# A change to a kernel

A Trainium2 kernel in Tile for eight cores. Each change is traced through the code before it is run; then its result is given, and at the end why.

## The inputs

From the reference program:

~~~python
kernel_name = 'mk_perceiver_d1_seqx_r2_49ff15'
~~~

The reference program's inputs, by name, type and shape, before any split over the cores:

~~~text
x: bfloat16 [1, 512, 512]
ctx_768: bfloat16 [1, 8192, 384]
L0_xattn_Wq: bfloat16 [512, 1024]
L0_xattn_Wk: bfloat16 [384, 1024]
L0_xattn_Wv: bfloat16 [384, 1024]
L0_xattn_Wo: bfloat16 [1024, 512]
L0_xattn_bo: bfloat16 [512]
L0_attn_Wq: bfloat16 [512, 512]
L0_attn_Wk: bfloat16 [512, 512]
L0_attn_Wv: bfloat16 [512, 512]
L0_attn_Wo: bfloat16 [512, 512]
L0_ffn_router_w: bfloat16 [512, 8]
L0_ffn_w_in: bfloat16 [8, 512, 512]
L0_ffn_b_in: bfloat16 [8, 512]
L0_ffn_w_out: bfloat16 [8, 512, 512]
L0_ffn_b_out: bfloat16 [8, 512]
~~~

## The kernel

This version passes the check below. Lines that stand in the diff are not repeated here, as marked.

~~~python
import math
import ml_dtypes
import numpy as np
import concourse.bass as bass
import concourse.tile as tile
from concourse import mybir
BF = mybir.dt.bfloat16
F32 = mybir.dt.float32
ACT = mybir.ActivationFunctionType
ALU = mybir.AluOpType
GROUPS = [list(range(8))]
NC = 8
EPS = 1e-5
BIG = 3.0e38
def input_shard_spec():
    ax = ("core_a", "core_b", "hbm")
    return {
        "x": (None, ax, None),
        "ctx_768": (None, ax, None),
        "L0_attn_Wq": (ax, None),
        "L0_attn_Wk": (ax, None),
        "L0_attn_Wv": (ax, None),
        "L0_attn_Wo": (ax, None),
    }
def _tables():
    bf = ml_dtypes.bfloat16
    cst = np.zeros((128, 272), np.float32)
    cst[:, 0:128] = np.eye(128)
    for r in range(8):
        for xx in range(16):
            cst[16 * r + xx, 128 + xx] = 1.0
    cst[:, 144:272] = 1.0
    inv = (1.0 / 10000.0 ** (np.arange(0, 32, 2, dtype=np.float32) / np.float32(32))).astype(np.float32)
    pos = np.arange(512, dtype=np.float32)
    fr = np.outer(pos, inv).astype(np.float32)
    cos, sin = np.cos(fr), np.sin(fr)
    rope = np.zeros((8, 128, 4, 64), np.float32)
    sc = -1.0 / math.sqrt(32.0)
    for d in range(128):
        j = d % 32
        f = j % 16
        sg = -1.0 if j < 16 else 1.0
        for r in range(8):
            p = slice(64 * r, 64 * r + 64)
            rope[r, d, 0] = cos[p, f]
            rope[r, d, 1] = sg * sin[p, f]
            rope[r, d, 2] = cos[p, f] * sc
            rope[r, d, 3] = sg * sin[p, f] * sc
    mask = np.zeros((8, 128, 4, 8, 16), np.float32)
    t, r, xx = np.meshgrid(np.arange(4), np.arange(8), np.arange(16), indexing="ij")
    tok = 64 * r + 16 * t + xx
    for c in range(8):
        for i in range(128):
            mask[c, i] = np.where(tok > 64 * c + i % 64, BIG, 0.0)
    return cst.astype(bf), rope.reshape(8, 128, 256), mask.reshape(8, 128, 512).astype(bf)
class Kernel:
    def __init__(self, tc, ins, outs):
        self.tc, self.nc, self.ins, self.outs = tc, tc.nc, ins, outs
    def load(self):
        nc, sp, ins = self.nc, self.sp, self.ins
        cst, rope, mask = _tables()
        cst_d = nc.inline_tensor(cst, name="cst_tab")
        rope_d = nc.inline_tensor(rope, name="rope_tab")
        mask_d = nc.inline_tensor(mask, name="mask_tab")
        S, A = nc.sync, nc.scalar
        pid = nc.sync.partition_id()
        self.x0 = sp.tile([64, 512], BF, name="x0")
        S.dma_start(out=self.x0[:], in_=ins["x"][0])
        self.cst = sp.tile([128, 272], BF, name="cst")
        A.dma_start(out=self.cst[:], in_=cst_d[:, :])
        self.ctx = [sp.tile([128, 4, 384], BF, tag="cx", name=f"ctx{i}", bufs=2) for i in range(2)]
        cv = ins["ctx_768"][0].rearrange("(k p) c -> p k c", p=128)
        wqv = ins["L0_xattn_Wq"][:, :].rearrange("(c p) n -> p c n", p=128)
        wkv = ins["L0_xattn_Wk"][:, :].rearrange("(c p) n -> p c n", p=128)
        wvv = ins["L0_xattn_Wv"][:, :].rearrange("(c p) n -> p c n", p=128)
# ... lines 76 to 93 stand in the diff
        self.mask = sp.tile([128, 512], BF, name="mask")
        S.dma_start(out=self.mask[:], in_=mask_d[bass.ds(pid, 1), :, :].rearrange("o p f -> (o p) f"))
        self.wrb = sp.tile([128, 4, 8], BF, name="wrb")
        S.dma_start(out=self.wrb[:], in_=ins["L0_ffn_router_w"][:, :].rearrange("(c p) n -> p c n", p=128))
        self.bin = sp.tile([128, 512], BF, name="bin")
        nc.gpsimd.memset(self.bin[:], 0.0)
        S.dma_start(out=self.bin[0:8, :], in_=ins["L0_ffn_b_in"][:, :])
        self.bout = sp.tile([128, 512], BF, name="bout")
        nc.gpsimd.memset(self.bout[:], 0.0)
        S.dma_start(out=self.bout[0:8, :], in_=ins["L0_ffn_b_out"][:, :])
        self.wo = sp.tile([128, 8, 512], BF, name="wo")
        self.win = [sp.tile([128, 4, 512], BF, name=f"win{e}") for e in range(8)]
        self.wout = [sp.tile([128, 4, 512], BF, name=f"wout{e}") for e in range(6)]
        wov = ins["L0_xattn_Wo"][:, :].rearrange("(c p) n -> p c n", p=128)
        self.bulk = [(self.wo[:, 0:4, :], wov[:, 0:4, :]), (self.wo[:, 4:8, :], wov[:, 4:8, :])]
        self.bulk += [(self.win[e][:], ins["L0_ffn_w_in"][e].rearrange("(c p) n -> p c n", p=128)) for e in range(8)]
        self.bulk += [(self.wout[e][:], ins["L0_ffn_w_out"][e].rearrange("(c p) n -> p c n", p=128)) for e in range(6)]
        self.ident = self.cst[:, 0:128]
        self.sel = self.cst[:, 128:144]
        self.mhalf = sp.tile([128, 1], F32, name="mhalf")
        nc.gpsimd.memset(self.mhalf[:], -0.5)
        self.id32 = sp.tile([64, 64], F32, name="id32")
        nc.gpsimd.tensor_copy(self.id32[:], self.cst[0:64, 0:64])
        self.wr = sp.tile([128, 4, 8], F32, name="wr")
        nc.gpsimd.tensor_copy(self.wr[:], self.wrb[:])
    def late_weights(self):
        w = self.sp.tile([128, 2, 4, 512], BF, tag="wq", name="wout67")
        for e in (6, 7):
            self.wout.append(w[:, e - 6])
            self.bulk.append((w[:, e - 6], self.ins["L0_ffn_w_out"][e].rearrange("(c p) n -> p c n", p=128)))
    def load_bulk(self, behind):
        if not self.bulk:
            return
        dst, src = self.bulk.pop(0)
        d = self.nc.sync.dma_start(out=dst, in_=src)
        self.after(d, behind)
    def after(self, late, early):
        self.tc.add_manual_dep(late.ins, early.ins.name, mybir.DependencyInfo(mybir.DependencyClass.Sync, mybir.DependencyReason.DATA), reason="paced load")
    def wcol(self, w, c, j):
        return w[0][:, c, 128 * j : 128 * j + 128] if j < 2 else w[1][:, c, 128 * j - 256 : 128 * j - 128]
    def kvbank(self, dt=F32):
        return self.pp.tile([128, 512 if dt is F32 else 1024], dt, tag="kv", name="kvb", bufs=1)
    def sbank(self):
# ... lines 137 to 157 stand in the diff
        if fill:
            self.warm(fill)
        ps = self.kvbank(dt)
        ident = self.id32[:] if fp32 else self.ident[0:64, 0:64]
        for c in range(4):
            nc.tensor.transpose(ps[:, 64 * c : 64 * c + 64], xn[:, 128 * c : 128 * c + 128], ident)
        xt = sp.tile([128, 4, 64], BF, name=f"xt{tag}")
        nc.vector.tensor_copy(xt[:].rearrange("p c t -> p (c t)"), ps[:, 0:256])
        if not fp32:
            return xt
        x32 = sp.tile([128, 4, 64], F32, name=f"x32{tag}")
        nc.scalar.copy(x32[:].rearrange("p c t -> p (c t)"), ps[:, 0:256])
# ... lines 170 to 177 stand in the diff
        for h in range(2):
            for d in range(4):
                for c in range(4):
                    nc.tensor.matmul(ps[:, h, 64 * d : 64 * d + 64], lhsT=self.wq[:, c, 512 * h + 128 * d : 512 * h + 128 * d + 128], rhs=xt[:, c, :], start=c == 0, stop=c == 3)
            qm = sp.tile([128, 256], BF, name=f"qm{h}")
            nc.vector.tensor_copy(qm[:], ps[:, h, 0:256])
            qa = sp.tile([128, 8, 256], BF, name=f"qall{h}")
            self.allgather(qa[:], qm[:])
            self.qall.append(qa)
    def ctx_transpose(self):
        nc, sp = self.nc, self.sp
        self.ctxT = [sp.tile([128, 3, 512], BF, name=f"ctxT{i}") for i in range(2)]
        for i in range(2):
            ps = self.sbank()[:].rearrange("p a n -> p (a n)").bitcast(BF)
            for c in range(3):
                for k in range(4):
                    o = 512 * c + 128 * k
                    nc.tensor.transpose(ps[:, o : o + 128], self.ctx[i][:, k, 128 * c : 128 * c + 128], self.ident)
                if c % 2 == 0:
                    nc.vector.tensor_copy(self.ctxT[i][:, c, :], ps[:, 512 * c : 512 * c + 512])
                else:
                    nc.scalar.copy(self.ctxT[i][:, c, :], ps[:, 512 * c : 512 * c + 512])
    def exchange(self, dst, src, **kw):
        tc = self.tc
        with tc.collective(replica_groups=GROUPS, shared_outs=[dst], sems=1) as cc:
            (recv,) = cc.sems
            inc = cc.remote_dma_broadcast_einops(dst, src, remote_sem=recv, **kw)
            cc.wait_inc(recv, inc, acquire=[dst])
    def allgather(self, dst, src):
# ... lines 207 to 239 stand in the diff
        self.V[j, i] = self.sp.tile([128, 4, 2, 65], BF, tag=f"V{i}", name=f"V{i}", bufs=2)
        nc.gpsimd.memset(self.V[j, i][:, :, :, 64:65], 1.0)
        nc.vector.tensor_copy(self.V[j, i][:, :, :, 0:64], ps[:].rearrange("p (k a d) -> p k a d", k=4, a=2))
    def alloc_kv(self):
# ... lines 244 to 250 stand in the diff
        j, hq, kp = u // 8, (u // 4) % 2, u % 4
        s = self.sbank()
        for i in range(2):
            k = 2 * kp + i
            for a in range(2):
                p = slice(64 * a, 64 * a + 64)
                q = self.qall[j // 4][p, :, 64 * (j % 4) + 32 * hq : 64 * (j % 4) + 32 * hq + 32].rearrange("p r (t x) -> p t r x", t=2)
                nc.tensor.matmul(s[:, a, 256 * i : 256 * i + 256], lhsT=self.KT[j, k // 4][p, 128 * (k % 4) : 128 * (k % 4) + 128], rhs=q, start=True, stop=True)
        P = self.sp.tile([128, 2, 512], BF, tag="P", name="P", bufs=4)
        self.exps[u] = nc.scalar.activation(out=P[:], in_=s[:], func=ACT.Exp, scale=0.125)
        self.P[u] = P
    def pv(self, u, cc):
        nc = self.nc
        j, hq, kp = u // 8, (u // 4) % 2, u % 4
        if kp == 0:
            self.O = self.obank()
        P, O = self.P.pop(u), self.O
        for i in range(2):
            k = 2 * kp + i
            for a in range(2):
                for t in range(2):
                    o = 65 * (2 * t + a)
                    nc.tensor.matmul(O[:, o : o + 65], lhsT=P[:, a, 256 * i + 128 * t : 256 * i + 128 * t + 128], rhs=self.V[j, k // 4][:, k % 4, a, :], start=(k == 0 and a == 0 and t == 0), stop=(k == 7), skip_group_check=True)
        if kp == 3:
            if hq == 0:
                self.osb = self.sp.tile([128, 4, 4, 64], BF, tag="osb", name="osb", bufs=2)
            osb = self.osb
            ov = O[:, 0:260].rearrange("p (t a f) -> p t a f", t=2, a=2)
            nc.vector.tensor_copy(osb[:, 2 * hq : 2 * hq + 2, 0:2, :], ov[:, :, :, 0:64])
            nc.vector.tensor_copy(osb[:, 2 * hq : 2 * hq + 2, 2:4, :], ov[:, :, :, 64:65].to_broadcast([128, 2, 2, 64]))
            if hq == 1:
                inc = cc.remote_dma_broadcast_einops(self.recv[j][:], osb[:].rearrange("p t a f -> p t (a f)"), remote_sem=cc.sems[j], rearrange="R (S p) t f -> S (R p) t f")
                cc.wait_inc(cc.sems[j], inc, acquire=[self.recv[j][:]])
    def combine(self, j):
        nc = self.nc
        ps = self.kvbank()
        r = self.recv[j]
        for g in (1, 0):
            for t in range(4):
                nc.tensor.matmul(ps[:, 64 * g + 16 * t : 64 * g + 16 * t + 16], lhsT=r[:, t, 128 * g : 128 * g + 128], rhs=self.sel, start=True, stop=True)
        rinv = self.sp.tile([128, 64], F32, tag="rinv", name="rinv", bufs=2)
        if True:
            cb = self.sp.tile([128, 128], F32, tag="comb", name="comb", bufs=2)
            nc.vector.tensor_copy(cb[:], ps[:, 0:128])
            nc.vector.reciprocal(rinv[:], cb[:, 64:128])
            nc.vector.tensor_tensor(self.OT[j][:], cb[:, 0:64], rinv[:], op=ALU.mult)
# ... lines 297 to 306 stand in the diff
                for s in range(32):
                    j, r = s // 4, s % 4
# ... lines 309 to 443 stand in the diff
        top = sp.tile([64, 8], F32, name="top")
        nc.vector.max(out=top[:], in_=lg[0:64, 0:8])
        nm = sp.tile([64, 1], F32, name="nm")
        nc.vector.tensor_scalar(nm[:], top[:, 0:1], -1.0, None, ALU.mult)
        ex = sp.tile([64, 8], F32, name="ex")
        es = sp.tile([64, 1], F32, name="es")
        nc.scalar.activation(out=ex[:], in_=lg[0:64, 0:8], func=ACT.Exp, bias=nm[:], accum_out=es[:])
        mk = sp.tile([64, 8], F32, name="mk")
        nc.vector.scalar_tensor_tensor(out=mk[:], in0=lg[0:64, 0:8], scalar=top[:, 1:2], in1=ex[:], op0=ALU.is_ge, op1=ALU.mult)
        er = sp.tile([64, 1], F32, name="er")
# ... lines 454 to 502 stand in the diff
        return hh
    def run(self):
        tc = self.tc
        with tc.sbuf_pool(name="sb", bufs=1) as self.sp, tc.psum_pool(name="ps", bufs=1) as self.pp:
            self.load()
            self.alloc_kv()
            self.front()
# ... lines 510 to 516 stand in the diff
~~~

## The check

Each version is built for the chip and then run in the instruction-level simulator with its race detector on. The run must end, and the outputs must be finite and agree with the reference within bounds. A version can fail by a data race, a semaphore race, a deadlock, NaN or inf, wrong values, a read of memory that it has not written, or a refusal by the build. The simulator fills memory that was never written with NaN and refuses most reads of bytes that still belong to an earlier tile. Tile gives a tile its slot at its first write; tiles of one tag take their slots in the order in which the code first writes them, while other ready work may be reordered; a deadlock over slots is found when the kernel is built. The race detector takes semaphore waits and drains, with what follows from them, as order. Queue order serves between TensorE's matmuls and transposes, except in the row-tile case below; on another engine it does not order a compute instruction's write after an earlier compute instruction's read, whatever the distance. It also counts as data races, when nothing orders them, two engines on one PSUM bank and 32-partition quadrant, reads included; two matmuls from different row tiles of one tiling mode into one bank and quadrant; and two Pool instructions in which different Q7 cores both read or both write the same 16 partitions, the cores being counted from each operand's start partition. A wait on an engine's compute instruction covers its earlier compute instructions. Most reads of SBUF or PSUM bytes last written under another tensor's name are refused, padding included.

## Change 1, to the kernel above

~~~diff
--- before.py
+++ after.py
@@ -76,18 +76,18 @@
         self.wq = sp.tile([128, 4, 1024], BF, tag="wq", name="wq")
         self.wk = [sp.tile([128, 3, n], BF, name=f"wk{n}") for n in (256, 768)]
         self.wv = [sp.tile([128, 3, n], BF, name=f"wv{n}") for n in (256, 768)]
+        A.dma_start(out=self.wq[:, :, 0:512], in_=wqv[:, :, 0:512])
         S.dma_start(out=self.ctx[0][:], in_=cv[:, 0:4, :])
         A.dma_start(out=self.wk[0][:], in_=wkv[:, :, 0:256])
         S.dma_start(out=self.ctx[1][:], in_=cv[:, 4:8, :])
-        A.dma_start(out=self.wq[:, :, 0:512], in_=wqv[:, :, 0:512])
-        S.dma_start(out=self.wv[0][:], in_=wvv[:, :, 0:256])
-        A.dma_start(out=self.wq[:, :, 512:1024], in_=wqv[:, :, 512:1024])
+        A.dma_start(out=self.wv[0][:], in_=wvv[:, :, 0:256])
+        S.dma_start(out=self.wq[:, :, 512:1024], in_=wqv[:, :, 512:1024])
         S.dma_start(out=self.wk[1][:], in_=wkv[:, :, 256:1024])
         S.dma_start(out=self.wv[1][:], in_=wvv[:, :, 256:1024])
         self.aw = sp.tile([128, 2, 512], BF, name="aw")
         for k, n in enumerate(("Wq", "Wk", "Wv", "Wo")):
             S.dma_start(out=self.aw[64 * (k % 2) : 64 * (k % 2) + 64, k // 2, :], in_=ins[f"L0_attn_{n}"][:, :])
-        self.bo = sp.tile([64, 512], BF, tag="xn", name="bo")
+        self.bo = sp.tile([64, 512], BF, name="bo")
         S.dma_start(out=self.bo[:], in_=ins["L0_xattn_bo"][:].unsqueeze(0).to_broadcast([64, 512]))
         self.rope = sp.tile([128, 4, 64], F32, name="rope")
         S.dma_start(out=self.rope[:].rearrange("p a b -> p (a b)"), in_=rope_d[bass.ds(pid, 1), :, :].rearrange("o p f -> (o p) f"))
@@ -137,21 +137,14 @@
         return self.pp.tile([128, 2, 512], F32, tag="s", name="sb", bufs=3)
     def obank(self):
         return self.pp.tile([128, 512], F32, tag="o", name="ob", bufs=1)
-    def warm(self, n, cols=512):
-        if n:
-            d = self.sbank()
-            for _ in range(n):
-                self.nc.tensor.matmul(d[:, 0, 0:cols], lhsT=self.wo[:, 0, 0:128], rhs=self.wo[:, 1, 0:cols], start=True, stop=True)
     def layernorm(self, src, tag, fp32=False, bank=None, fill=0):
         nc, sp = self.nc, self.sp
         st = sp.tile([64, 6], F32, name=f"st{tag}")
         nc.vector.bn_stats(out=st[:], in_=src)
         mv = sp.tile([64, 2], F32, name=f"mv{tag}")
         nc.vector.bn_aggr(out=mv[:], in_=st[:])
-        ve = sp.tile([64, 1], F32, name=f"ve{tag}")
-        nc.vector.tensor_scalar(ve[:], mv[:, 1:2], EPS, None, ALU.add)
         rs = sp.tile([64, 1], F32, name=f"rs{tag}")
-        nc.gpsimd.tensor_tensor(rs[:], ve[:], self.mhalf[0:64, :], op=ALU.pow)
+        nc.gpsimd.scalar_tensor_tensor(out=rs[:], in0=mv[:, 1:2], scalar=EPS, in1=self.mhalf[0:64, :], op0=ALU.add, op1=ALU.pow)
         dt = F32 if fp32 else BF
         xn = sp.tile([64, 512], dt, tag="xf" if fp32 else "xn", name=f"xn{tag}")
         nc.vector.tensor_scalar(xn[:], src, mv[:, 0:1], rs[:], ALU.subtract, ALU.mult)
@@ -170,8 +163,6 @@
         return xt, x32
     def front(self):
         nc, sp = self.nc, self.sp
-        self.xb = sp.tile([64, 512], F32, tag="xb", name="xb")
-        nc.gpsimd.tensor_tensor(self.xb[:], self.x0[:], self.bo[:], op=ALU.add)
         xt = self.layernorm(self.x0[:], "a")
         self.qall = []
         ps = self.sbank()
@@ -207,33 +198,35 @@
         self.exchange(dst, src, repeat="R p f -> S p R f")
     def weights_exchange(self, cc):
         nc, sp = self.nc, self.sp
-        wt = sp.tile([128, 3, 4, 128], BF, name="wtl")
+        wt = sp.tile([128, 2, 4, 128], BF, name="wtl")
         ps = self.kvbank(BF)
         for g in range(2):
             for c in range(4):
                 o = (4 * g + c) * 128
                 nc.tensor.transpose(ps[:, o : o + 128], self.aw[:, g, 128 * c : 128 * c + 128], self.ident)
         nc.vector.tensor_copy(wt[:, 0].rearrange("p c o -> p (c o)"), ps[:, 0:512])
-        nc.vector.tensor_copy(wt[:, 2].rearrange("p c o -> p (c o)"), ps[:, 512:1024])
-        sv = wt[:, 0].rearrange("p c (h u j) -> p (c h) u j", u=2, j=16)
-        dv = wt[:, 1].rearrange("p c (h u j) -> p (c h) u j", u=2, j=16)
-        nc.gpsimd.tensor_copy(dv[:, :, 0, :], sv[:, :, 1, :])
-        nc.gpsimd.tensor_copy(dv[:, :, 1, :], sv[:, :, 0, :])
-        dv = self.wt[:].rearrange("p g c w (r o) -> p (g c w) r o", r=8)
-        sv = wt[:].rearrange("p g c (w o) -> p (g c w) o", w=2)
+        nc.vector.tensor_copy(wt[:, 1].rearrange("p c o -> p (c o)"), ps[:, 512:1024])
+        dv = self.wt[:].rearrange("p g c w (r o) -> p g (c w) r o", r=8)
+        sv = wt[:].rearrange("p g c (w o) -> p g (c w) o", w=2)
         for h in range(2):
-            inc = cc.remote_dma_broadcast_einops(dv[:, 12 * h : 12 * h + 12], sv[:, 12 * h : 12 * h + 12], remote_sem=cc.sems[8 + h], repeat="R p m o -> S p m R o")
-            cc.wait_inc(cc.sems[8 + h], inc, acquire=[self.wt[:]])
-    def proj_k(self, j, i):
-        nc = self.nc
-        ps = self.kvbank()
+            inc = cc.remote_dma_broadcast_einops(dv[:, h], sv[:, h], remote_sem=cc.sems[8 + h], repeat="R p m o -> S p m R o")
+            cc.wait_inc(cc.sems[8 + h], inc, acquire=[self.wt[:, h]])
+    def rotated_weights(self):
+        for c in range(4):
+            sv = self.wt[:, 0, c].rearrange("p w (h u j) -> p (w h) u j", u=2, j=16)
+            dv = self.wrot[:, c].rearrange("p w (h u j) -> p (w h) u j", u=2, j=16)
+            for u in range(2):
+                self.nc.gpsimd.tensor_copy(dv[:, :, u, :], sv[:, :, 1 - u, :])
+    def proj_k(self, j, i, ps=None):
+        nc = self.nc
+        ps = self.kvbank() if ps is None else ps
         for c in range(3):
             nc.tensor.matmul(ps[:], lhsT=self.wcol(self.wk, c, j), rhs=self.ctxT[i][:, c, :], start=c == 0, stop=c == 2)
         self.KT[j, i] = self.sp.tile([128, 512], BF, tag=f"KT{i}", name=f"KT{i}", bufs=2)
         nc.vector.tensor_copy(self.KT[j, i][:], ps[:])
-    def proj_v(self, j, i):
-        nc = self.nc
-        ps = self.kvbank()
+    def proj_v(self, j, i, ps=None):
+        nc = self.nc
+        ps = self.kvbank() if ps is None else ps
         for k in range(4):
             for c in range(3):
                 nc.tensor.matmul(ps[:, 128 * k : 128 * k + 128], lhsT=self.ctxT[i][:, c, 128 * k : 128 * k + 128], rhs=self.wcol(self.wv, c, j), start=c == 0, stop=c == 2)
@@ -244,7 +237,8 @@
         sp = self.sp
         self.KT, self.V = {}, {}
         self.recv = [sp.tile([128, 4, 256], BF, name=f"recv{j}") for j in range(8)]
-        self.wt = sp.tile([128, 3, 4, 2, 512], BF, tag="wt", name="wtall")
+        self.wt = sp.tile([128, 2, 4, 2, 512], BF, tag="wt", name="wtall")
+        self.wrot = sp.tile([128, 4, 2, 512], BF, name="wrot")
         self.OT = [sp.tile([128, 64], BF, name=f"OT{j}") for j in range(8)]
     def qk(self, u):
         nc = self.nc
@@ -297,10 +291,10 @@
     def cross(self):
         nc, tc = self.nc, self.tc
         self.exps, self.P = {}, {}
-        for i in range(2):
-            self.proj_k(0, i)
-        for i in range(2):
-            self.proj_v(0, i)
+        for f in (self.proj_k, self.proj_v):
+            b = self.sbank()
+            for i in range(2):
+                f(0, i, b[:, i, :])
         with tc.collective(replica_groups=GROUPS, shared_outs=[r[:] for r in self.recv] + [self.wt[:]], sems=10) as cc:
             with tc.manual_schedule(engines={mybir.EngineType.PE}):
                 self.qk(0)
@@ -309,135 +303,163 @@
                     for u in (2 * s + 1, 2 * s + 2):
                         if u < 64:
                             self.qk(u)
-                    if r == 2 and j > 0:
-                        self.combine(j - 1)
+                    if r == 0 and j > 1:
+                        self.combine(j - 2)
+                    if s == 30:
+                        self.combine(6)
                     if s > 0:
                         self.pv(2 * s - 1, cc)
                     if j < 7:
                         (self.proj_k if r < 2 else self.proj_v)(j + 1, r % 2)
-                    elif r == 3:
+                    elif s == 31:
                         self.wops = self.kvbank()
+                        self.residual()
                         for m in range(7):
                             self.wo_mm(m)
                     self.pv(2 * s, cc)
-                    if s == 5:
+                    if s == 1:
                         self.weights_exchange(cc)
-                    if s >= 2:
+                    if s == 16:
+                        self.rotated_weights()
+                    if s >= 6:
                         self.load_bulk(self.exps[2 * s])
                 self.pv(63, cc)
-        self.combine7()
+    def residual(self):
+        for b in (self.x0, self.bo):
+            self.nc.tensor.matmul(self.wops[0:64, :], lhsT=self.ident[0:64, 0:64], rhs=b[:], start=b is self.x0, stop=False)
+    def wo_mm(self, m):
+        self.nc.tensor.matmul(self.wops[0:64, :], lhsT=self.OT[m][:], rhs=self.wo[:, m, :], start=False, stop=m == 7)
+    def warm(self, n):
+        if n:
+            d = self.sbank()
+            for _ in range(n):
+                self.nc.tensor.matmul(d[:, 0, :], lhsT=self.wo[:, 0, 0:128], rhs=self.wo[:, 1, :], start=True, stop=True)
     def combine7(self):
         nc = self.nc
+        self.warm(6)
         ps = self.obank()
         r = self.recv[7]
         for g in (1, 0):
             for t in range(4):
                 nc.tensor.matmul(ps[:, 64 * g + 16 * t : 64 * g + 16 * t + 16], lhsT=r[:, t, 128 * g : 128 * g + 128], rhs=self.sel, start=True, stop=True)
+        self.warm(2)
         rinv = self.sp.tile([128, 64], F32, tag="rinv", name="rinv", bufs=2)
         nc.vector.reciprocal(rinv[:], ps[:, 64:128])
         nc.vector.tensor_tensor(self.OT[7][:], ps[:, 0:64], rinv[:], op=ALU.mult)
         self.wo_mm(7)
         self.x1 = self.sp.tile([64, 512], F32, tag="x1", name="x1")
-        nc.vector.tensor_tensor(self.x1[:], self.wops[0:64, :], self.xb[:], op=ALU.add)
-    def wo_mm(self, m):
-        self.nc.tensor.matmul(self.wops[0:64, :], lhsT=self.OT[m][:], rhs=self.wo[:, m, :], start=m == 0, stop=m == 7)
-    def self_attn(self):
+        nc.scalar.copy(self.x1[:], self.wops[0:64, :])
+    def self_attn(self, cc):
         nc, sp, tc = self.nc, self.sp, self.tc
-        xt = self.layernorm(self.x1[:], "b", fill=8)
-        wt = self.wt
+        kall, vall = self.kall, self.vall
+        xt = self.layernorm(self.wops[0:64, :], "b", fill=7)
+        wt, wr = self.wt, self.wrot
         qk = sp.tile([128, 2, 4, 64], BF, name="qk")
-        kall = sp.tile([128, 8, 256], BF, tag="cx", name="kall", bufs=2)
-        vall = sp.tile([128, 4, 512], BF, tag="cx", name="vall", bufs=2)
         def proj(u):
             s = self.sbank()
             t = sp.tile([128, 2, 4, 64], F32, tag="rt", name="rt")
-            for g in range(2):
+            for g, w in ((0, wt[:, 0]), (1, wr)):
                 for d in range(4):
                     for c in range(4):
-                        nc.tensor.matmul(s[:, g, 64 * d : 64 * d + 64], lhsT=wt[:, g, c, u, 128 * d : 128 * d + 128], rhs=xt[:, c, :], start=c == 0, stop=c == 3)
+                        nc.tensor.matmul(s[:, g, 64 * d : 64 * d + 64], lhsT=w[:, c, u, 128 * d : 128 * d + 128], rhs=xt[:, c, :], start=c == 0, stop=c == 3)
                 tab = self.rope[:, (2 if u == 0 else 0) + g, :].unsqueeze(1).to_broadcast([128, 4, 64])
                 nc.vector.tensor_tensor(t[:, g], s[:, g, 0:256].rearrange("p (c i) -> p c i", c=4), tab, op=ALU.mult)
             nc.vector.tensor_tensor(qk[:, u], t[:, 0], t[:, 1], op=ALU.add)
         proj(1)
-        self.allgather(kall[:], qk[:, 1].rearrange("p c i -> p (c i)"))
-        ps = self.kvbank()
+        inc = cc.remote_dma_broadcast_einops(kall[:], qk[:, 1].rearrange("p c i -> p (c i)"), remote_sem=cc.sems[0], repeat="R p f -> S p R f")
+        ps = self.obank()
         for c in range(4):
-            nc.tensor.matmul(ps[0:64, :], lhsT=xt[:, c, :], rhs=wt[:, 2, c, 0, :], start=c == 0, stop=c == 3)
+            nc.tensor.matmul(ps[0:64, :], lhsT=xt[:, c, :], rhs=wt[:, 1, c, 0, :], start=c == 0, stop=c == 3)
         vs = sp.tile([64, 512], BF, name="vs")
         nc.scalar.copy(vs[:], ps[0:64, :])
-        self.exchange(vall[:], vs[:], repeat="R (t x) f -> S (R x) t f", sizes={"t": 4})
+        inc2 = cc.remote_dma_broadcast_einops(vall[:], vs[:], remote_sem=cc.sems[1], repeat="R (t x) f -> S (R x) t f", sizes={"t": 4})
         proj(0)
-        OT = self.obank()
+        cc.wait_inc(cc.sems[0], inc, acquire=[kall[:]])
+        cc.wait_inc(cc.sems[1], inc2, acquire=[vall[:]])
+        self.warm(3)
+        O = self.obank()
         L = sp.tile([128, 8], F32, name="L")
-        S, PT = {}, {}
+        R = sp.tile([128, 8], F32, name="R")
+        on = sp.tile([128, 2, 4, 32], BF, name="on")
+        S, PT, PP = {}, {}, {}
         def score(a):
             S[a] = s = self.sbank()
             p = slice(32 * a, 32 * a + 32)
-            for cc in range(2):
+            for b in range(2):
                 for u in range(2):
-                    c = 2 * cc + u
+                    c = 2 * b + u
                     kk = kall[p, :, 64 * c : 64 * c + 64].rearrange("p r (t x) -> p t r x", t=4)
-                    nc.tensor.matmul(s[64 * u : 64 * u + 64, cc, :], lhsT=qk[p, 0, c, :], rhs=kk, start=True, stop=True)
+                    nc.tensor.matmul(s[64 * u : 64 * u + 64, b, :], lhsT=qk[p, 0, c, :], rhs=kk, start=True, stop=True)
         def soft(n):
-            a, cc = n // 2, n % 2
-            s = S[a]
+            s = S[n // 2][:, n % 2, :]
             m = sp.tile([128, 1], F32, tag="am", name="am", bufs=4)
-            nc.vector.tensor_tensor_reduce(out=s[:, cc, :], in0=s[:, cc, :], in1=self.mask[:], scale=1.0, scalar=BIG, op0=ALU.add, op1=ALU.min, accum_out=m[:])
-            P = sp.tile([128, 512], BF, tag="P", name="AP", bufs=4)
-            nc.scalar.activation(out=P[:], in_=s[:, cc, :], func=ACT.Exp, scale=-1.0, bias=m[:], accum_out=L[:, n : n + 1])
-            r = sp.tile([128, 1], F32, tag="ar", name="ar", bufs=4)
-            nc.vector.reciprocal(r[:], L[:, n : n + 1])
-            P2 = sp.tile([128, 512], BF, tag="AP2", name="AP2", bufs=2)
-            nc.vector.tensor_scalar(P2[:], P[:], r[:], None, ALU.mult)
-            pt = s[:, cc, :].bitcast(BF)
+            nc.vector.tensor_tensor_reduce(out=s, in0=s, in1=self.mask[:], scale=1.0, scalar=BIG, op0=ALU.add, op1=ALU.min, accum_out=m[:])
+            PP[n] = sp.tile([128, 512], BF, tag="P", name="AP", bufs=4)
+            nc.scalar.activation(out=PP[n][:], in_=s, func=ACT.Exp, scale=-1.0, bias=m[:], accum_out=L[:, n : n + 1])
+        def trans(n):
+            pt = S[n // 2][:, n % 2, :].bitcast(BF)
             for t in range(4):
-                nc.tensor.transpose(pt[:, 128 * t : 128 * t + 128], P2[:, 128 * t : 128 * t + 128], self.ident)
-            PT[n] = sp.tile([128, 512], BF, tag="APT", name="APT", bufs=3)
-            if n % 2:
+                nc.tensor.transpose(pt[:, 128 * t : 128 * t + 128], PP[n][:, 128 * t : 128 * t + 128], self.ident)
+            PT[n] = sp.tile([128, 512], BF, tag="APT", name="APT", bufs=4)
+            if n in (6, 4):
+                nc.scalar.copy(PT[n][:], pt[:, 0:512])
+            else:
                 nc.vector.tensor_copy(PT[n][:], pt[:, 0:512])
-            else:
-                nc.scalar.copy(PT[n][:], pt[:, 0:512])
         def pv(n):
-            a, cc = n // 2, n % 2
-            p = slice(32 * a, 32 * a + 32)
+            a, b = n // 2, n % 2
+            v = vall[:].rearrange("p t (b u a d) -> p t b u a d", b=2, u=2, a=4)
+            for t in range(4):
+                nc.tensor.matmul(O[:, 64 * n : 64 * n + 64], lhsT=PT[n][:, 128 * t : 128 * t + 128], rhs=v[:, t, b, :, a, :], start=t == 0, stop=t == 3)
+        def norm(lo, hi):
+            nc.vector.reciprocal(R[:, 2 * lo : 2 * hi], L[:, 2 * lo : 2 * hi])
+            ov = O[:].rearrange("p (a b f) -> p b a f", a=4, b=2)
+            rv = R[:].rearrange("p (a b) -> p b a", b=2)
             for u in range(2):
-                c = 2 * cc + u
-                h = 4 * c + a
-                for t in range(4):
-                    nc.tensor.matmul(OT[p, 64 * c : 64 * c + 64], lhsT=vall[:, t, 32 * h : 32 * h + 32], rhs=PT[n][:, 128 * t + 64 * u : 128 * t + 64 * u + 64], start=t == 0, stop=t == 3)
-        with tc.manual_schedule(engines={mybir.EngineType.PE}):
-            for a in range(3):
-                score(a)
-            soft(0)
-            soft(1)
-            score(3)
-            soft(2)
-            soft(3)
-            pv(0)
-            pv(1)
-            soft(4)
-            soft(5)
-            pv(2)
-            pv(3)
-            soft(6)
-            soft(7)
-            pv(4)
-            pv(5)
-            pv(6)
-            pv(7)
-        on = sp.tile([128, 4, 64], BF, name="on")
-        nc.vector.tensor_copy(on[:].rearrange("p c i -> p (c i)"), OT[:, 0:256])
-        ps = self.kvbank()
+                p = slice(64 * u, 64 * u + 64)
+                nc.vector.tensor_tensor(on[p, :, lo:hi, :], ov[p, :, lo:hi, 32 * u : 32 * u + 32], rv[p, :, lo:hi].unsqueeze(3).to_broadcast([64, 2, hi - lo, 32]), op=ALU.mult)
+        for a in range(3):
+            score(a)
+        for n in range(3):
+            soft(n)
+        trans(0)
+        soft(3)
+        trans(1)
+        score(3)
+        soft(4)
+        trans(2)
+        pv(0)
+        soft(5)
+        trans(3)
+        pv(1)
+        soft(6)
+        trans(4)
+        pv(2)
+        soft(7)
+        trans(5)
+        pv(3)
+        pv(4)
+        trans(6)
+        pv(5)
+        norm(0, 3)
+        self.warm(2)
+        trans(7)
+        pv(6)
+        pv(7)
+        norm(3, 4)
+        self.x2p = self.kvbank()
+        nc.tensor.matmul(self.x2p[0:64, :], lhsT=self.id32[:], rhs=self.x1[:], start=True, stop=False)
+        pt = self.sbank()[:].rearrange("p a n -> p (a n)").bitcast(BF)
+        for b in range(2):
+            nc.tensor.transpose(pt[:, 128 * b : 128 * b + 128], on[:, b].rearrange("p a d -> p (a d)"), self.ident)
+        onT = sp.tile([128, 4, 64], BF, name="onT")
+        nc.vector.tensor_copy(onT[:].rearrange("p c i -> p (c i)"), pt[:, 0:256])
         for c in range(4):
-            nc.tensor.matmul(ps[0:64, :], lhsT=on[:, c, :], rhs=wt[:, 2, c, 1, :], start=c == 0, stop=c == 3)
+            nc.tensor.matmul(self.x2p[0:64, :], lhsT=onT[:, c, :], rhs=wt[:, 1, c, 1, :], start=False, stop=c == 3)
         self.x2 = sp.tile([64, 512], F32, tag="xb", name="x2")
-        nc.vector.tensor_tensor(self.x2[:], ps[0:64, :], self.x1[:], op=ALU.add)
+        nc.scalar.copy(self.x2[:], self.x2p[0:64, :])
     def moe(self):
-        nc, sp = self.nc, self.sp
-        xt, x32 = self.layernorm(self.x2[:], "c", fp32=True, fill=8)
-        H = []
-        for b in range(2):
-            H.append(self.expert_in(b, xt))
+        nc, sp, tc = self.nc, self.sp, self.tc
+        xt, x32 = self.layernorm(self.x2p[0:64, :], "c", fp32=True, fill=7)
         lg = self.kvbank()
         for c in range(4):
             nc.tensor.matmul(lg[0:64, 0:8], lhsT=x32[:, c, :], rhs=self.wr[:, c, :], start=c == 0, stop=c == 3)
@@ -454,49 +476,59 @@
         nc.vector.reciprocal(er[:], es[:])
         gate = sp.tile([64, 8], BF, name="gate")
         nc.vector.tensor_scalar(gate[:], mk[:], er[:], None, ALU.mult)
+        hs = [self.sbank() for _ in range(2)]
+        H = [hs[b // 2][:, b % 2, :] for b in range(4)]
+        self.expert_in(0, xt, H[0])
+        self.expert_in(1, xt, H[1])
+        self.expert_in(2, xt, H[2])
         G = self.obank()
         for e in range(8):
             nc.tensor.matmul(G[:, 64 * e : 64 * e + 64], lhsT=gate[:, e : e + 1].to_broadcast([64, 128]), rhs=self.ident[0:64, 0:64], start=True, stop=True)
+        gt = self.sbank()
+        nc.tensor.matmul(gt[0:8, 0, 0:64], lhsT=gate[:], rhs=self.ident[0:64, 0:64], start=True, stop=True)
         Gs = sp.tile([128, 8, 64], BF, name="Gs")
         nc.vector.tensor_copy(Gs[:].rearrange("p e i -> p (e i)"), G[:])
-        gt = self.kvbank()
-        nc.tensor.matmul(gt[0:8, 0:64], lhsT=gate[:], rhs=self.ident[0:64, 0:64], start=True, stop=True)
         gts = sp.tile([128, 64], BF, name="gts")
         nc.gpsimd.memset(gts[:], 0.0)
-        nc.vector.tensor_copy(gts[0:8, :], gt[0:8, 0:64])
-        hgs = [self.expert_act(0, H[0], Gs), self.expert_act(1, H[1], Gs)]
-        for b in (2, 3):
-            hgs.append(self.expert_act(b, self.expert_in(b, xt), Gs))
-        Y = self.obank()
-        nc.tensor.matmul(Y[0:64, :], lhsT=gts[:], rhs=self.bout[:], start=True, stop=False)
-        for b in range(4):
-            for u in range(2):
-                e = 2 * b + u
-                for d in range(4):
-                    h = d % 2
-                    nc.tensor.matmul(Y[64 * h : 64 * h + 64, :], lhsT=hgs[b][:, u, d, :], rhs=self.wout[e][:, d, :], start=(h == 1 and e == 0 and d == 1), stop=(e == 7 and d >= 2))
-        ob = sp.tile([64, 512], BF, name="ob")
-        t1 = sp.tile([64, 512], F32, tag="x1", name="t1")
-        nc.vector.tensor_tensor(t1[:], Y[0:64, :], self.x2[:], op=ALU.add)
-        nc.vector.tensor_tensor(ob[:], Y[64:128, :], t1[:], op=ALU.add)
-        oall = sp.tile([64, 8, 512], BF, tag="wt", name="oall")
-        self.allgather(oall[:], ob[:])
-        nc.sync.dma_start(out=self.outs[0][0].rearrange("(r p) f -> p r f", r=8), in_=oall[:])
-    def expert_in(self, b, xt):
-        nc = self.nc
-        H = self.sbank()
+        nc.vector.tensor_copy(gts[0:8, :], gt[0:8, 0, 0:64])
+        self.expert_in(3, xt, H[3])
+        hgs = [self.expert_act(b, H[b], Gs) for b in range(4)]
+        Y = [self.kvbank(), self.obank()]
+        zs = [slice(256 * z, 256 * z + 256) for z in range(2)]
+        for z in range(2):
+            nc.tensor.matmul(Y[z][0:64, 0:256], lhsT=self.id32[:], rhs=self.x2[:, zs[z]], start=True, stop=False, skip_group_check=True)
+        for z in range(2):
+            nc.tensor.matmul(Y[z][0:64, 0:256], lhsT=gts[:], rhs=self.bout[:, zs[z]], start=False, stop=False, skip_group_check=True)
+        oall = self.oall
+        ob = sp.tile([64, 2, 256], BF, name="ob")
+        with tc.collective(replica_groups=GROUPS, shared_outs=[o[:] for o in oall], sems=2) as cc:
+            for z in range(2):
+                for b in range(4):
+                    for u in range(2):
+                        e = 2 * b + u
+                        for d in range(4):
+                            h = d % 2
+                            nc.tensor.matmul(Y[z][64 * h : 64 * h + 64, 0:256], lhsT=hgs[b][:, u, d, :], rhs=self.wout[e][:, d, zs[z]], start=(h == 1 and e == 0 and d == 1), stop=(e == 7 and d >= 2), skip_group_check=True)
+                yh = sp.tile([64, 256], F32, tag="yh", name="yh", bufs=2)
+                nc.scalar.copy(yh[:], Y[z][64:128, 0:256])
+                nc.vector.tensor_tensor(ob[:, z], Y[z][0:64, 0:256], yh[:], op=ALU.add)
+                inc = cc.remote_dma_broadcast_einops(oall[z][:], ob[:, z], remote_sem=cc.sems[z], repeat="R p f -> S p R f")
+                cc.wait_inc(cc.sems[z], inc, acquire=[oall[z][:]])
+                eng = nc.sync if z == 0 else nc.scalar
+                eng.dma_start(out=self.outs[0][0].rearrange("(r p) f -> p r f", r=8)[:, :, zs[z]], in_=oall[z][:])
+    def expert_in(self, b, xt, H):
+        nc = self.nc
         for u in range(2):
             e = 2 * b + u
             for d in range(4):
-                o = H[:, 0, 256 * u + 64 * d : 256 * u + 64 * d + 64]
+                o = H[:, 256 * u + 64 * d : 256 * u + 64 * d + 64]
                 nc.tensor.matmul(o, lhsT=self.bin[:, 128 * d : 128 * d + 128], rhs=self.ident[:, e : e + 1].to_broadcast([128, 64]), start=True, stop=False)
                 for c in range(4):
                     nc.tensor.matmul(o, lhsT=self.win[e][:, c, 128 * d : 128 * d + 128], rhs=xt[:, c, :], start=False, stop=c == 3)
-        return H
     def expert_act(self, b, H, Gs):
         nc, sp = self.nc, self.sp
         hg = sp.tile([128, 2, 4, 64], BF, tag="hg", name="hg", bufs=2)
-        nc.scalar.activation(out=hg[:].rearrange("p e d i -> p (e d i)"), in_=H[:, 0, :], func=ACT.Gelu_apprx_tanh)
+        nc.scalar.activation(out=hg[:].rearrange("p e d i -> p (e d i)"), in_=H, func=ACT.Gelu_apprx_tanh)
         hh = sp.tile([128, 2, 4, 64], BF, tag="P", name="hh", bufs=4)
         for u in range(2):
             nc.vector.tensor_tensor(hh[:, u], hg[:, u], Gs[:, 2 * b + u, :].unsqueeze(1).to_broadcast([128, 4, 64]), op=ALU.mult)
@@ -510,7 +542,13 @@
             self.ctx_transpose()
             self.late_weights()
             self.cross()
-            self.self_attn()
-            self.moe()
+            self.kall = self.sp.tile([128, 8, 256], BF, tag="cx", name="kall", bufs=2)
+            self.vall = self.sp.tile([128, 4, 512], BF, tag="cx", name="vall", bufs=2)
+            self.oall = [self.sp.tile([64, 8, 256], BF, name=f"oall{z}") for z in range(2)]
+            with tc.manual_schedule(engines={mybir.EngineType.PE}):
+                with tc.collective(replica_groups=GROUPS, shared_outs=[self.kall[:], self.vall[:]], sems=2) as cc:
+                    self.combine7()
+                    self.self_attn(cc)
+                self.moe()
 def kernel(tc: tile.TileContext, ins: dict, outs: list) -> None:
     Kernel(tc, ins, outs).run()
~~~

### Trace

1. The diff, in order.
- Loads: `wq` halves, `wv[0]` and `wk` change queues; `bo` leaves tag "xn" for its own slot.
- Layernorm: `ve` goes; one Pool `scalar_tensor_tensor` makes `rs`.
- `front`: the `xb` sum goes.
- Weights: `wtl` and `wt` shrink from 3 groups to 2; new `wrot`; sems 8 and 9 carry one group each.
- `cross`: first projections use "s" banks; combines are delayed; the residual enters `wops` by matmul.
- `self_attn`: one collective with two sems, new order of score, soft, trans and pv; `R`, `onT`, `x2p`; "APT" goes 3 to 4; "AP2" goes.
- `moe`: output in two halves, new `oall0`, `oall1`, `yh`; `oall` leaves tag "wt".
- `run`: `combine7`, `self_attn` and `moe` under one manual PE schedule.

2. Loads. `wq[:, :, 0:512]` is on the ACT queue and 512:1024 on SP, so both halves are still written before the q matmuls. All 64 partitions of `bo` are written under its own name before `residual` reads them. Tile makes the waits; closes.

3. Layernorm. `in0=mv[:, 1:2]` and `in1=self.mhalf[0:64, :]` are both SBUF and start at partition 0, so Pool touches no PSUM. (var+EPS)^-0.5 is the old value. The Trainium skill does not say whether Pool takes this instruction with pow; the old line already used pow there.

4. Does `src=self.wops[0:64, :]` clash with `ps = self.kvbank(dt)`, as "kv" has one slot? The readers of `wops` are `nc.scalar.copy(self.x1[:], ...)`, bn_stats and the subtract, all traced before the transposes and none needing the new bank. The slot frees. `x2p` in `moe` has the same shape: the copy to `x2` and the layernorm reads precede the new bank. No cycle.

5. Weights exchange. `dv` is [128, 2, 8, 8, 64] and `sv` [128, 2, 8, 64]; h = 0 sends q,k and h = 1 sends v,o. `wt[:, 1, c, 0]` is V and `wt[:, 1, c, 1]` is Wo, matching the reads. `rotated_weights` merges w (step 512) and h (16 of 32) in one step of 32, and swaps 16-column halves; this equals rotating before the gather. It reads `wt[:, 0]` at s=16, behind the sem 8 wait issued at s=1.

6. Combines. s=8 gives combine(0), s=12 combine(1), s=28 combine(5), s=30 combine(6): seven in all. j=6's last pv is u=55, issued at s=28 as 2*28-1, so `recv[6]` is sent before s=30. At s=31 `wops` takes "kv", `residual` starts with `x0`, and `OT[0..6]` exist. `wo_mm(7)` ends the group with stop. `wo` is loaded at s=6 and 7.

7. Bulk: 2+8+6+2 = 18 entries against 26 trips from s=6 to 31; every entry is issued.

8. Attention slots. "s" has three: scores 0, 1, 2 fill them; `score(3)` follows `trans(1)`, the last user of S[0]. `warm(2)` follows trans(3), freeing S[1]; the on-transpose bank follows trans(5); the later warm follows trans(7). "P": soft(4) after trans(0), soft(5) after trans(1), soft(7) after trans(3). "APT" with four: trans(4) after pv(0), trans(7) after pv(3). No slot waits on later PE work.

9. Attention values. P is no longer scaled, so O must be divided by L. n=2a+b sits at column 64n; `"p (a b f) -> p b a f"` reads that. Row half u takes columns 32u. norm(0,3) uses L[:, 0:6], written by soft 0 to 5, and O from pv 0 to 5. `on[:, b]` transposed gives rows 32a+d and columns 64u+i, hence c=2b+u in `onT`. The norm reads share O's bank with pv(6) and pv(7); Tile orders same-bank pairs within a tensor. Closes.

10. Score row tiles: each a has its own "s" tile, so a = 0, 1 and 2 share no bank; `score(3)` takes the slot of S[0], behind `trans(1)`, its last user.

11. Output. Y[z] starts rows 0:64 with the `id32` matmul and rows 64:128 at e=0, d=1; these are different quadrants, so, as the Trainium skill's PSUM page says of zero regions, neither clears the other. `yh` is SBUF, so the ob add has one PSUM input. `hg` and `hh` fit: four `hh` in four "P" slots.

12. Does the pool still fit? The change adds several lasting tags. Per-partition bytes, tag by tag, at max size times bufs:
- x0 1024, cst 544, cx 2*4096 = 8192, wq 8192, wk 6144, wv 6144, aw 2048, bo 1024: 33312.
- rope, mask, bin, bout 4*1024, wrb 64: 37472.
- wo 8192, win 8*4096 = 32768, wout 6*4096 = 24576: 103008.
- id32 256, wr 128, small stats at least 64: 103456.
- xn 1024, xf 2048, three xt 1536, x32 1024: 109088.
- qm 1024, qall 8192, ctxT 6144, wtl 2048: 126496.
- KT 4096, V 4*1040 = 4160, recv 8*2048 = 16384: 151136.
- wt 2*4*2*512*2 = 16384, wrot 8192, OT 1024: 176736.
- P 4*2048 = 8192, osb 4096, rinv 512, comb 1024: 190560.
- x1 2048, qk 1024, rt 2048, vs 1024, L and R 64, on 512: 197280.
- APT 4096, onT 512, x2 2048: 203936.
- Gs 1024, gts 128, hg 2048: 207136.
- oall 2*4096 = 8192, ob 1024, yh 2048: 218400.

13. The limit. The Trainium skill's SBUF page gives 224 KiB active less 16 KiB of descriptor scratch, about 208 KiB, 212992 bytes. The sum is about 5400 over, before padding and the few-byte tiles. Is the count off? The same count for the old code: subtract bo 1024, oall 8192, yh 2048, onT 512, one APT 1024; wrot's 8192 was inside the larger wt; add AP2 2048 and wtl 1024. That gives about 208670, which fits with some 4300 spare. Growth is about 9730, more than the spare. So the count agrees with a passing parent and a child that does not fit.

14. Could partition height help? `oall` and `yh` use 64 partitions, but a tile's bytes are taken on all 128. Slots belong to tags for the pool's life and there is one SBUF pool, so early tiles such as `ctxT` or `qall` do not lend space to `oall`. The doubt left is whether this build reserves the full scratch; the printed lines do not show it.

15. Weighing. Slots, sems, banks and values close. The fault found is space: taking `oall` out of tag "wt" (8 KiB), with `bo`, `yh`, `onT` and the fourth APT, carries the pool past 208 KiB. It would be met at allocation, before any run. The forecast is a refusal by the build for lack of SBUF, held with moderate confidence because of the scratch size.

Verdict before the run: the build refuses it (chance of passing: 39 in 100).

### Result

The version was refused by the build.

~~~text
ValueError: I-184: Engine Pool is invalid for TensorScalarPtr instruction. Must be DVE. A scalar_tensor_tensor runs only on the Vector engine (DVE), and the compiler refuses the program. Use nc.vector.scalar_tensor_tensor
~~~

## Trying a fix

The message refuses a `scalar_tensor_tensor` on Pool: this TensorScalarPtr form exists only on DVE. The one printed call on Pool is `nc.gpsimd.scalar_tensor_tensor(out=rs[:], in0=mv[:, 1:2], scalar=EPS, ...)` in `layernorm`, which the change made by folding the add of EPS into the pow. `front` reaches it first, with tag "a". Step 3 checked memory and arithmetic and took the old `pow` as support, but that line was a Pool `tensor_tensor`, another instruction. A repair needs the same (var + EPS)^-0.5 from instructions each engine takes. The pair that passed in the parent, a Vector `tensor_scalar` into `ve` and a Pool `tensor_tensor` with `pow`, is proven; `pow` on Vector is not shown at any printed line. The other printed `scalar_tensor_tensor`, in `moe`, is already on Vector.

~~~diff
--- before.py
+++ after.py
@@ -145,5 +145,7 @@
         nc.vector.bn_aggr(out=mv[:], in_=st[:])
         rs = sp.tile([64, 1], F32, name=f"rs{tag}")
-        nc.gpsimd.scalar_tensor_tensor(out=rs[:], in0=mv[:, 1:2], scalar=EPS, in1=self.mhalf[0:64, :], op0=ALU.add, op1=ALU.pow)
+        ve = sp.tile([64, 1], F32, name=f"ve{tag}")
+        nc.vector.tensor_scalar(ve[:], mv[:, 1:2], EPS, None, ALU.add)
+        nc.gpsimd.tensor_tensor(rs[:], ve[:], self.mhalf[0:64, :], op=ALU.pow)
         dt = F32 if fp32 else BF
         xn = sp.tile([64, 512], dt, tag="xf" if fp32 else "xn", name=f"xn{tag}")
~~~

Both instructions ran in the parent with the same operands, so the refusal goes, and Tile makes the wait from Vector to Pool. The patch adds three tiles of 4 bytes per partition before padding. The new risk is what the refusal hid: step 12 counts 218400 bytes against 212992, and the message came before that count was tested. The slots, semaphores and values traced otherwise close. Space is the main doubt. Chance of passing: 60 in 100.

The patched version was refused by the build.

~~~text
ValueError: Not enough space for pool "sb" with 214.03125 kb per partition, max_allocated=0 in MemoryType.SB. There was 207.8740234375 kb per partition left
Pool allocated at kernel.py:540
~~~

### A second try, on top of the first

The run shows the first fault gone; the one it hid is that of steps 12 to 15. Pool "sb" asks 214.03125 kb per partition and 207.8740234375 kb was left, so 6.16 kb is missing. The three `ve` tiles restored are far too small to matter. The change took `oall` out of tag "wt" and gave `oall0` and `oall1` a slot each of 8 * 256 * 2 = 4096 bytes, 8 kb that the parent shared. The repair has to supply 6.16 kb; `bo`, `onT`, `yh` and the fourth "APT" are smaller and together give only 4.5 kb. One tile of 8192 bytes in tag "wt" gives all of it and keeps the two halves, as slices. `wt` is last read by the `x2p` matmuls, before `moe`. Two separate tiles there would wait for each other, as the tag has one slot.

~~~diff
--- before.py
+++ after.py
@@ -502,7 +502,7 @@
         for z in range(2):
             nc.tensor.matmul(Y[z][0:64, 0:256], lhsT=gts[:], rhs=self.bout[:, zs[z]], start=False, stop=False, skip_group_check=True)
-        oall = self.oall
+        oall = sp.tile([64, 2, 8, 256], BF, tag="wt", name="oall")
         ob = sp.tile([64, 2, 256], BF, name="ob")
-        with tc.collective(replica_groups=GROUPS, shared_outs=[o[:] for o in oall], sems=2) as cc:
+        with tc.collective(replica_groups=GROUPS, shared_outs=[oall[:]], sems=2) as cc:
             for z in range(2):
                 for b in range(4):
@@ -515,8 +515,8 @@
                 nc.scalar.copy(yh[:], Y[z][64:128, 0:256])
                 nc.vector.tensor_tensor(ob[:, z], Y[z][0:64, 0:256], yh[:], op=ALU.add)
-                inc = cc.remote_dma_broadcast_einops(oall[z][:], ob[:, z], remote_sem=cc.sems[z], repeat="R p f -> S p R f")
-                cc.wait_inc(cc.sems[z], inc, acquire=[oall[z][:]])
+                inc = cc.remote_dma_broadcast_einops(oall[:, z], ob[:, z], remote_sem=cc.sems[z], repeat="R p f -> S p R f")
+                cc.wait_inc(cc.sems[z], inc, acquire=[oall[:, z]])
                 eng = nc.sync if z == 0 else nc.scalar
-                eng.dma_start(out=self.outs[0][0].rearrange("(r p) f -> p r f", r=8)[:, :, zs[z]], in_=oall[z][:])
+                eng.dma_start(out=self.outs[0][0].rearrange("(r p) f -> p r f", r=8)[:, :, zs[z]], in_=oall[:, z])
     def expert_in(self, b, xt, H):
         nc = self.nc
@@ -547,5 +547,4 @@
             self.kall = self.sp.tile([128, 8, 256], BF, tag="cx", name="kall", bufs=2)
             self.vall = self.sp.tile([128, 4, 512], BF, tag="cx", name="vall", bufs=2)
-            self.oall = [self.sp.tile([64, 8, 256], BF, name=f"oall{z}") for z in range(2)]
             with tc.manual_schedule(engines={mybir.EngineType.PE}):
                 with tc.collective(replica_groups=GROUPS, shared_outs=[self.kall[:], self.vall[:]], sems=2) as cc:
~~~

The pool falls by 8 kb to 206.03125 kb, under 207.874 kb, with about 1.8 kb to spare. The parent already received its output in tag "wt", and `self.wt` is also sent and acquired in slices. The halves are disjoint bytes, so the first output DMA may read while the second half lands. The new risks are the collective's readiness waiting for the old `wt`, and a race or deadlock that neither refusal let the check reach. Chance of passing: 72 in 100.

The patched version passed the check.

The run confirms both patches together in the simulator; the patched version was not run on a chip. They cure both refusals. The change gives up its fused layernorm instruction and the output's own space: writes into `oall` wait for the last use of `wt`. "Two separate tiles there would wait for each other" was not run. The 206.03125 kb is arithmetic, printed by no run.

## Why change 1 failed

An engine has to take the instruction as a whole; that it takes the ALU operation in another instruction is not enough. The rule comes from the first message. In the kernel before the change the add ran on Vector as `tensor_scalar` and the power on Pool as `tensor_tensor`, and each is taken there. Operand memory, shapes and arithmetic play no part.

The second refusal follows another rule: each tag of a pool holds its largest tile times `bufs` for the pool's whole life, on all partitions, and the sum has to fit the space left. Before the change the output shared the slot of `wt`, which is dead by the time the output arrives.

On a chip. The build refuses this version, so no program exists and nothing reaches a chip.

The trace in hindsight. The trace's verdict was right, but its fault was not the one that the build reported first: step 15 says "The fault found is space". Step 3 met the deciding line and let it go with "the old line already used pow there"; that closing rested on a guess about the builder. Step 1 also misreads the loads: only `wq[:, :, 512:1024]` and `wv[0]` change queues, while the first `wq` half moves earlier on the ACT queue and both `wk` loads keep their queues; this slip has no part in either refusal.

Space was a real second fault, hidden by the first, and steps 12 to 14 found it. The second message gives 219168 bytes with the restored `ve` tiles, against the 218400 of step 12, which left out padding and the few-byte tiles. The doubt at the end of step 14 is settled: 207.8740234375 kb was left, just under the 208 KiB of step 13. Step 15 also placed that refusal at allocation, where it came. Once that space was found again, the patched version passed.

To carry over. When a change fuses two elementwise instructions into one, check that the engine it is issued on takes the new instruction, not only the ALU op: here Pool took `tensor_tensor` with pow but not `scalar_tensor_tensor`. A refusal can hide a second one, so a space total that comes out over the limit still has to be mended.
